# A change to a kernel

A Trainium2 kernel in Tile for eight cores. Each change is traced through the code before it is run; then its result is given, and at the end why.

## The inputs

From the reference program:

~~~python
kernel_name = 'mk_xattn_ffn_d1_seqx_r2_36c7b2'
~~~

The reference program's inputs, by name, type and shape, before any split over the cores:

~~~text
x: bfloat16 [32, 100, 512]
ctx_1024: bfloat16 [32, 722, 512]
L0_xattn_WQ: bfloat16 [512, 512]
L0_xattn_WK: bfloat16 [512, 512]
L0_xattn_WV: bfloat16 [512, 512]
L0_xattn_Wfc: bfloat16 [512, 512]
L0_xattn_bfc: bfloat16 [512]
L0_ffn_gate_w: bfloat16 [16, 512]
L0_ffn_Wg: bfloat16 [16, 1024, 512]
L0_ffn_Wu: bfloat16 [16, 1024, 512]
L0_ffn_Wd: bfloat16 [16, 512, 1024]
L0_ffn_Ws_g: bfloat16 [1024, 512]
L0_ffn_Ws_u: bfloat16 [1024, 512]
L0_ffn_Ws_d: bfloat16 [512, 1024]
~~~

## The kernel

This version passes the check below.

~~~python
import concourse.bass as bass
import concourse.tile as tile
from concourse import mybir
from concourse.masks import make_identity
from concourse.replica_groups import get_cc_xor_peer_info
BF = mybir.dt.bfloat16
F32 = mybir.dt.float32
ALU = mybir.AluOpType
ACT = mybir.ActivationFunctionType
AX = mybir.AxisListType.X
P = 128
NB = 4
T = 100
D = 512
DC = D // P
H = 16
DK = 32
E = 16
EL = 2
F = 1024
FC = F // P
CAP = 12
NT = NB * T
R = 8
SL = NB * CAP
NEG = -1e30
GROUP = [list(range(8))]
SEGS = [(0, 0, 0, 12, 0), (1, 0, 12, 4, 0), (1, 1, 0, 8, 4), (2, 1, 8, 8, 0), (2, 2, 0, 4, 8), (3, 2, 4, 12, 0)]
BLOCKS = {0: [0], 1: [0, 1], 2: [1, 2], 3: [2]}
def input_shard_spec():
    ax = ("core_a", "core_b", "hbm")
    return {
        "x": (ax, None, None),
        "ctx_1024": (ax, None, None),
        "L0_ffn_Wg": (ax, None, None),
        "L0_ffn_Wu": (ax, None, None),
        "L0_ffn_Wd": (ax, None, None),
    }
def kernel(tc, ins, outs):
    nc = tc.nc
    out = outs[0]
    x, ctx = ins["x"], ins["ctx_1024"]
    from contextlib import ExitStack
    es = ExitStack()
    with es:
        cp = es.enter_context(tc.tile_pool(name="const", bufs=1))
        wp = es.enter_context(tc.tile_pool(name="wts", bufs=1))
        ap = es.enter_context(tc.tile_pool(name="acts", bufs=1))
        sp = es.enter_context(tc.tile_pool(name="small", bufs=4))
        tp = es.enter_context(tc.tile_pool(name="tmp", bufs=3))
        att = ExitStack()
        aw = att.enter_context(tc.tile_pool(name="att", bufs=1))
        at = att.enter_context(tc.tile_pool(name="attmp", bufs=2))
        pp = es.enter_context(tc.tile_pool(name="ps", bufs=3, space=bass.MemoryType.PSUM))
        def ps(tag, shape, dt=F32):
            return pp.tile(shape, dt, name="ps_" + tag, tag=tag, bufs={"s": 2, "t": 2, "m": 2, "d": 2}[tag])
        xt = aw.tile([T, NB, D], BF, name="xt")
        ct = aw.tile([T, NB, D], BF, name="ct")
        bfc = cp.tile([T, D], BF, name="bfc")
        gw = cp.tile([E, D], BF, name="gw")
        for g in range(2):
            bs = slice(2 * g, 2 * g + 2)
            nc.sync.dma_start(out=xt[:, bs, :], in_=x[bs, :, :].rearrange("b t d -> t b d"))
            nc.scalar.dma_start(out=ct[:, bs, :], in_=ctx[bs, 0:T, :].rearrange("b t d -> t b d"))
        def wload(name, src, rows, cols, wp=wp):
            t = wp.tile([P, cols // P, rows], BF, name=name)
            nc.sync.dma_start_transpose(out=t[:], in_=src)
            return t
        nc.scalar.dma_start(out=gw[:], in_=ins["L0_ffn_gate_w"][:, :])
        wk = aw.tile([P, DC, D], BF, name="wk")
        for g in range(2):
            os_ = slice(g * D // 2, (g + 1) * D // 2)
            nc.sync.dma_start_transpose(out=wk[:, :, os_], in_=ins["L0_xattn_WK"][os_, :])
        wq = wload("wq", ins["L0_xattn_WQ"][:, :], D, D, aw)
        wv = wload("wv", ins["L0_xattn_WV"][:, :], D, D, aw)
        nc.scalar.dma_start(out=bfc[:], in_=ins["L0_xattn_bfc"][:].unsqueeze(0).to_broadcast([T, D]))
        wfc = wload("wfc", ins["L0_xattn_Wfc"][:, :], D, D, aw)
        wsg = wload("wsg", ins["L0_ffn_Ws_g"][:, :], F, D)
        wsu = wload("wsu", ins["L0_ffn_Ws_u"][:, :], F, D)
        wsd = wload("wsd", ins["L0_ffn_Ws_d"][:, :], D, F)
        wg, wu, wd = [], [], []
        for e in range(EL):
            wg.append(wload("wg%d" % e, ins["L0_ffn_Wg"][e, :, :], F, D))
            wu.append(wload("wu%d" % e, ins["L0_ffn_Wu"][e, :, :], F, D))
        for e in range(EL):
            wd.append(wload("wd%d" % e, ins["L0_ffn_Wd"][e, :, :], D, F))
        zero = cp.tile([P, D], BF, name="zero")
        nc.vector.memset(zero[:].bitcast(F32), 0.0)
        ident = cp.tile([P, P], BF, name="ident")
        make_identity(nc, ident[:])
        mask = cp.tile([T, 4, T], BF, name="mask")
        nc.gpsimd.memset(mask[:], 0.0)
        nc.gpsimd.affine_select(out=mask[:], in_=mask[:], compare_op=ALU.is_ge, fill=NEG, base=0,
                                pattern=[[0, 4], [-1, T]], channel_multiplier=1)
        nhalf = cp.tile([T, NB], F32, name="nhalf")
        nc.vector.memset(nhalf[:], -0.5)
        onesP = cp.tile([P, T], F32, name="onesP")
        nc.vector.memset(onesP[:], 1.0)
        def stats(src, mv):
            st = sp.tile([T, 6], F32, name="st")
            nc.vector.bn_stats(st[:], src)
            nc.vector.bn_aggr(mv, st[:])
        def rstd_of(var, r, n):
            nc.gpsimd.tensor_scalar(r, var, 1e-5, None, op0=ALU.add)
            nc.gpsimd.tensor_tensor(r, r, nhalf[:, :n], op=ALU.pow)
        man = ExitStack()
        man.enter_context(tc.manual_schedule(engines={mybir.EngineType.PE, mybir.EngineType.DVE, mybir.EngineType.Activation,
                                             mybir.EngineType.Pool}))
        kz = aw.tile([P, DC, 4, NT], BF, name="kz")
        for o in range(DC):
            (nc.vector if o < 2 else nc.gpsimd).memset(kz[:, o, :, :].bitcast(F32), 0.0)
        va = aw.tile([T, NB, H, DK + 1], BF, name="va")
        nc.gpsimd.memset(va[:, :, :, DK:DK + 1], 1.0)
        identf = cp.tile([P, P], F32, name="identf")
        make_identity(nc, identf[:])
        kT = aw.tile([P, DC, NT], BF, name="kT")
        qT = aw.tile([P, DC, NT], BF, name="qT")
        xT = aw.tile([P, DC, NT], BF, name="xT")
        cT = aw.tile([P, DC, NT], BF, name="cT")
        def warm(n, tag="s"):
            pz = ps(tag, [P, D])
            for _ in range(n):
                nc.tensor.matmul(pz[:], zero[:, 0:P], zero[:], start=True, stop=True)
        warm(8)
        for b in range(NB):
            pc = ps("t", [P, DC, T], BF)
            for c in range(DC):
                nc.tensor.transpose(pc[:, c, :], ct[:, b, c * P:(c + 1) * P], ident[:T, :T])
            nc.scalar.copy(cT[:, :, b * T:(b + 1) * T], pc[:])
        mv1 = cp.tile([T, NB, 2], F32, name="mv1")
        rs1 = []
        def kz_copy(o):
            for i in range(4):
                s = slice(32 * i, 32 * i + 32)
                nc.vector.tensor_copy(kz[s, o, i, :], kT[s, o, :])
        def stats1(g):
            for b in (2 * g, 2 * g + 1):
                stats(xt[:, b, :], mv1[:, b, :])
            r = sp.tile([T, 2], F32, name="rstd2")
            rstd_of(mv1[:, 2 * g:2 * g + 2, 1], r[:], 2)
            rs1.append(r)
        def norm1(b):
            xn = at.tile([T, D], BF, name="xn", bufs=4)
            nc.vector.tensor_scalar(xn[:], xt[:, b, :], mv1[:, b, 0:1], rs1[b // 2][:, b % 2:b % 2 + 1],
                                    op0=ALU.subtract, op1=ALU.mult)
            return xn
        def tr1(b, xn):
            px = ps("t", [P, DC, T], BF)
            for c in range(DC):
                nc.tensor.transpose(px[:, c, :], xn[:, c * P:(c + 1) * P], ident[:T, :T])
            (nc.scalar.copy if b % 2 else nc.vector.tensor_copy)(xT[:, :, b * T:(b + 1) * T], px[:])
        pvs = {}
        def st_v(b, half):
            if half == 0:
                pvs[b] = ps("d", [T, D])
            pv = pvs[b]
            for c in (2 * half, 2 * half + 1):
                nc.tensor.matmul(pv[:], cT[:, c, b * T:(b + 1) * T], wv[:, c, :], start=c == 0, stop=c == DC - 1)
            if half:
                (nc.vector.tensor_copy if b < 2 else nc.scalar.copy)(
                    va[:, b, :, 0:DK], pv[:].rearrange("p (h k) -> p h k", k=DK))
        gwT = cp.tile([P, DC, E], F32, name="gwT")
        gsum = cp.tile([T, E], F32, name="gsum")
        pg = ps("d", [P, DC, E], BF)
        for c in range(DC):
            nc.tensor.transpose(pg[:, c, :], gw[:, c * P:(c + 1) * P], ident[:E, :E])
        stats1(0)
        stats1(1)
        nc.vector.tensor_copy(gwT[:], pg[:])
        xn = [norm1(b) for b in range(NB)]
        for o in range(DC):
            pk = ps("m", [P, NT])
            for c in range(DC):
                nc.tensor.matmul(pk[:], wk[:, c, o * P:(o + 1) * P], cT[:, c, :], start=c == 0, stop=c == DC - 1)
            nc.scalar.copy(kT[:, o, :], pk[:])
            if o in (1, 2):
                tr1(2 * o - 2, xn[2 * o - 2])
                tr1(2 * o - 1, xn[2 * o - 1])
        for o in range(DC):
            kz_copy(o)
        for o in range(DC):
            pq = ps("m", [P, NT])
            for c in range(DC):
                nc.tensor.matmul(pq[:], wq[:, c, o * P:(o + 1) * P], xT[:, c, :], start=c == 0, stop=c == DC - 1)
            nc.scalar.mul(qT[:, o, :], pq[:], DK ** -0.5)
        x1 = ap.tile([T, NB, D], F32, name="x1")
        for b in range(NB):
            nc.gpsimd.tensor_tensor(x1[:, b, :], xt[:, b, :], bfc[:], op=ALU.add)
        ones = cp.tile([NB * E, T], F32, name="ones")
        nc.gpsimd.memset(ones[:], 1.0)
        jv = cp.tile([T, CAP], F32, name="jv")
        nc.gpsimd.iota(jv[:], pattern=[[1, CAP]], base=1, channel_multiplier=0, allow_small_or_imprecise_dtypes=True)
        wmat = ap.tile([T, NB, 2, EL, R, 16], BF, name="wmat")
        nc.gpsimd.memset(wmat[:].rearrange("p b k e r i -> p (b k e r i)").bitcast(F32), 0.0)
        hh = ap.tile([T, NB, D], BF, name="hh")
        hT = ap.tile([P, DC, NT], BF, name="hT")
        lg = ap.tile([T, NB, E], F32, name="lg")
        pex, pTs, yns, yTs, zs, rsb = {}, {}, {}, {}, {}, {}
        def st_a(b, o):
            bs = slice(b * T, (b + 1) * T)
            if o == 0:
                pex[b] = at.tile([T, H, T], BF, name="pex")
            s_ps = ps("s", [T, 4, T])
            nc.tensor.matmul(s_ps[:], ident[:T, :T], mask[:], start=True, stop=False)
            nc.tensor.matmul(s_ps[:], qT[:, o, bs], kz[:, o, :, bs], start=False, stop=True)
            nm = sp.tile([T, 4], F32, name="nm")
            nc.vector.tensor_reduce(nm[:], s_ps[:], axis=AX, op=ALU.max, negate=True)
            for i in range(4):
                nc.scalar.activation(pex[b][:, 4 * o + i, :], s_ps[:, i, :], ACT.Exp, bias=nm[:, i:i + 1])
        def st_b(b, g):
            if g == 0:
                pTs[b] = at.tile([T, H, T], BF, name="pT")
            pt = ps("t", [T, 8, T], BF)
            for h in range(8):
                nc.tensor.transpose(pt[:, h, :], pex[b][:, 8 * g + h, :], ident[:T, :T])
            nc.vector.tensor_copy(pTs[b][:, 8 * g:8 * g + 8, :], pt[:])
        def st_c(b, g):
            if g == 0:
                yns[b] = at.tile([T, H, DK], BF, name="yn")
            py = ps("m", [T, 8, DK + 1])
            for h in range(8):
                nc.tensor.matmul(py[:, h, :], pTs[b][:, 8 * g + h, :], va[:, b, 8 * g + h, :], start=True, stop=True)
            ri = sp.tile([T, 8], F32, name="ri")
            nc.vector.reciprocal(ri[:], py[:, :, DK])
            nc.vector.tensor_tensor(yns[b][:, 8 * g:8 * g + 8, :], py[:, :, 0:DK],
                                    ri[:].unsqueeze(2).to_broadcast([T, 8, DK]), op=ALU.mult)
        def st_d0(b, halves=(0, 1)):
            if halves[0] == 0:
                yTs[b] = ps("d", [P, DC, T], BF), at.tile([P, DC, T], BF, name="yT")
            pyT, yT = yTs[b]
            ynf = yns[b][:].rearrange("p h k -> p (h k)")
            cs = slice(2 * halves[0], 2 * halves[-1] + 2)
            for c in range(DC)[cs]:
                nc.tensor.transpose(pyT[:, c, :], ynf[:, c * P:(c + 1) * P], ident[:T, :T])
            (nc.scalar.copy if b >= 2 else nc.vector.tensor_copy)(yT[:, cs, :], pyT[:, cs, :])
        def st_fc(b, halves=(0, 1), tag="d"):
            if halves[0] == 0:
                rsb[b] = ps(tag, [T, D])
            for c in range(DC)[2 * halves[0]:2 * halves[-1] + 2]:
                nc.tensor.matmul(rsb[b][:], yTs[b][1][:, c, :], wfc[:, c, :], start=c == 0, stop=c == DC - 1)
        def st_x1(b):
            nc.vector.tensor_tensor(x1[:, b, :], rsb[b][:], x1[:, b, :], op=ALU.add)
        mv2 = cp.tile([T, NB, 2], F32, name="mv2")
        r2 = cp.tile([T, NB], F32, name="r2")
        def st_stat(b):
            stats(x1[:, b, :], mv2[:, b, :])
            rstd_of(mv2[:, b, 1:2], r2[:, b:b + 1], 1)
        nb2 = cp.tile([T, NB], F32, name="nb2")
        def st_nb(b):
            nc.gpsimd.tensor_scalar(nb2[:, b:b + 1], mv2[:, b, 0:1], r2[:, b:b + 1], -1.0, op0=ALU.mult, op1=ALU.mult)
        def st_ln(b):
            nc.scalar.activation(hh[:, b, :], x1[:, b, :], ACT.Identity, bias=nb2[:, b:b + 1], scale=r2[:, b:b + 1])
        def st_x1T(b, tag):
            pxT = ps(tag, [P, DC, T])
            for c in range(DC):
                nc.tensor.transpose(pxT[:, c, :], x1[:, b, c * P:(c + 1) * P], identf[:T, :T])
            zs[b] = at.tile([P, DC, T], F32, name="x1T", bufs=4)
            nc.scalar.copy(zs[b][:], pxT[:])
        def st_lg(b, tag):
            pgl = ps(tag, [T, E])
            for c in range(DC):
                nc.tensor.matmul(pgl[:], zs[b][:, c, :], gwT[:, c, :], start=c == 0, stop=c == DC - 1)
            rsb[b] = pgl
        def st_lgd(b):
            nc.vector.scalar_tensor_tensor(lg[:, b, :], gsum[:], mv2[:, b, 0:1], rsb[b][:], op0=ALU.mult, op1=ALU.subtract)
        def st_hT(b):
            ph = ps("t", [P, DC, T], BF)
            for c in range(DC):
                nc.tensor.transpose(ph[:, c, :], hh[:, b, c * P:(c + 1) * P], ident[:T, :T])
            nc.scalar.copy(hT[:, :, b * T:(b + 1) * T], ph[:])
        def st_gsum():
            pg = ps("t", [T, E])
            for c in range(DC):
                nc.tensor.matmul(pg[:], onesP[:], gwT[:, c, :], start=c == 0, stop=c == DC - 1)
            nc.vector.tensor_copy(gsum[:], pg[:])
        hs = ap.tile([P, FC, NT], BF, name="hs")
        todo = [(pair, f, i) for pair in range(2) for f in range(FC) for i in range(2)]
        pend_a, pend_d, cur = [], [], {}
        def up_pe(n):
            for _ in range(min(n, len(todo))):
                pair, f, i = todo.pop(0)
                ts = slice(pair * 2 * T, pair * 2 * T + 2 * T)
                fs = slice(f * P, (f + 1) * P)
                if i == 0:
                    cur[0] = ps("sm"[f % 2], [P, 2, 2 * T])
                gu = cur[0]
                w = (wsg, wsu)[i]
                for c in range(DC):
                    nc.tensor.matmul(gu[:, i, :], w[:, c, fs], hT[:, c, ts], start=c == 0, stop=c == DC - 1)
                if i:
                    pend_a.append((hs[:, f, ts], gu))
        def up_act(n):
            for _ in range(min(n, len(pend_a))):
                dst, gu = pend_a.pop(0)
                ga = tp.tile([P, 2 * T], BF, name="gs", bufs=5)
                nc.scalar.activation(ga[:], gu[:, 0, :], ACT.Gelu)
                pend_d.append((dst, ga, gu))
        def up_dve(n):
            for _ in range(min(n, len(pend_d))):
                dst, ga, gu = pend_d.pop(0)
                nc.vector.tensor_tensor(dst, ga[:], gu[:, 1, :], op=ALU.mult)
        def up_pool(n):
            for _ in range(min(n, len(pend_a))):
                up_act(1)
                dst, ga, gu = pend_d.pop(0)
                ub = tp.tile([P, 2 * T], BF, name="ub", bufs=2)
                nc.scalar.copy(ub[:], gu[:, 1, :])
                nc.gpsimd.tensor_tensor(dst, ga[:], ub[:], op=ALU.mult)
        def up(n):
            for _ in range(n):
                up_pe(2)
                up_act(1)
                up_dve(1)
        NU = 2 * NB
        for k in range(NU):
            b, odd = divmod(k, 2)
            st_a(b, 2 * odd)
            if k < NB:
                st_v(k, 0)
            if k >= 5 and odd:
                st_fc(b - 2, (0,))
            if k >= 6 and not odd:
                st_x1(b - 3)
            if k >= 1:
                st_b((k - 1) // 2, (k - 1) % 2)
            if k >= 4 and not odd:
                st_d0(b - 2)
            st_a(b, 2 * odd + 1)
            if k >= 2:
                st_c((k - 2) // 2, odd)
            if k < NB:
                st_v(k, 1)
            if k >= 5 and odd:
                st_fc(b - 2, (1,))
            if k == 0:
                st_gsum()
            if k >= 6 and not odd:
                st_x1T(b - 3, "d")
        st_lg(0, "s")
        st_c(3, 0)
        st_d0(2)
        st_x1(1)
        st_b(3, 1)
        st_d0(3, (0,))
        st_fc(2, tag="s")
        st_stat(0)
        st_nb(0)
        st_c(3, 1)
        st_x1T(1, "m")
        st_fc(3, (0,))
        st_d0(3, (1,))
        st_x1(2)
        st_lgd(0)
        st_ln(0)
        st_lg(1, "m")
        st_stat(1)
        st_nb(1)
        st_fc(3, (1,))
        st_x1T(2, "s")
        st_x1(3)
        warm(2, "t")
        st_hT(0)
        st_ln(1)
        st_stat(3)
        st_x1T(3, "t")
        st_lg(2, "s")
        st_stat(2)
        st_lgd(1)
        st_lgd(2)
        st_hT(1)
        st_lg(3, "m")
        st_lgd(3)
        st_nb(2)
        st_nb(3)
        st_ln(2)
        nc.vector.tensor_tensor(lg[:], lg[:], r2[:].unsqueeze(2).to_broadcast([T, NB, E]), op=ALU.mult)
        m = sp.tile([T, NB], F32, name="m")
        nc.vector.tensor_reduce(m[:], lg[:], axis=AX, op=ALU.min)
        nc.vector.tensor_tensor(lg[:], lg[:], m[:].unsqueeze(2).to_broadcast([T, NB, E]), op=ALU.subtract)
        ex = ap.tile([T, NB, E], F32, name="ex")
        nc.scalar.activation(ex[:], lg[:], ACT.Exp, scale=-1.0)
        up_pe(6)
        sm = sp.tile([T, NB], F32, name="sm")
        nc.vector.tensor_reduce(sm[:], ex[:], axis=AX, op=ALU.add)
        rs = sp.tile([T, NB], F32, name="rs")
        nc.vector.reciprocal(rs[:], sm[:])
        sc = ap.tile([T, NB, E], F32, name="sc")
        nc.vector.tensor_tensor(sc[:], ex[:], rs[:].unsqueeze(2).to_broadcast([T, NB, E]), op=ALU.mult)
        NE = NB * E
        pst = ps("t", [NE, T])
        nc.tensor.transpose(pst[:], sc[:].rearrange("p b e -> p (b e)"), identf[:T, :T])
        scT = ap.tile([NE, T], F32, name="scT")
        nc.vector.tensor_copy(scT[:], pst[:])
        m8a = sp.tile([NE, 8], F32, name="m8a")
        nc.vector.max(m8a[:], scT[:])
        sc2 = ap.tile([NE, T], F32, name="sc2")
        nc.vector.match_replace(sc2[:], m8a[:], scT[:], -1.0)
        up_pe(2)
        up_pool(2)
        up_pe(4)
        st_ln(3)
        up_pool(1)
        m8b = sp.tile([NE, 8], F32, name="m8b")
        nc.vector.max(m8b[:], sc2[:])
        maskT = ap.tile([NE, T], F32, name="maskT")
        nc.vector.tensor_scalar(maskT[:], scT[:], m8b[:, 3:4], None, op0=ALU.is_ge)
        posT = ap.tile([NE, T], F32, name="posT")
        nc.vector.tensor_tensor_scan(posT[:], ones[:], maskT[:], 0.0, op0=ALU.mult, op1=ALU.add)
        mposT = ap.tile([NE, T], BF, name="mposT")
        nc.vector.tensor_tensor(mposT[:], posT[:], maskT[:], op=ALU.mult)
        pmp = ps("t", [T, NE], BF)
        nc.tensor.transpose(pmp[:], mposT[:], ident[:NE, :NE])
        st_hT(2)
        up_pe(2)
        up_pool(1)
        st_hT(3)
        oh = ap.tile([T, NB, E, CAP], BF, name="oh")
        snd = ap.tile([P, R, EL, DC, NB, CAP], BF, name="snd")
        rcv = ap.tile([P, R, EL, DC, SL], BF, name="rcv")
        for b in range(NB):
            nc.vector.tensor_tensor(oh[:, b, :, :], pmp[:, b * E:(b + 1) * E].unsqueeze(2).to_broadcast([T, E, CAP]),
                                    jv[:].unsqueeze(1).to_broadcast([T, E, CAP]), op=ALU.is_equal)
        for b in range(NB):
            for c2 in range(2):
                pd = ps("td"[c2], [P, 2, E * CAP])
                for c in range(2):
                    cc_ = 2 * c2 + c
                    nc.tensor.matmul(pd[:, c, :], hh[:, b, cc_ * P:(cc_ + 1) * P],
                                     oh[:, b, :, :].rearrange("p e j -> p (e j)"), start=True, stop=True)
                dst = snd[:, :, :, 2 * c2:2 * c2 + 2, b, :].rearrange("p s e c j -> p c (s e) j")
                src = pd[:].rearrange("p c (s j) -> p c s j", j=CAP)
                if c2 or b == 3:
                    nc.scalar.copy(dst, src)
                else:
                    nc.vector.tensor_copy(dst, src)
            if b % 2:
                up_pe(2)
        up_act(2)
        up_dve(2)
        att.close()
        fp = es.enter_context(tc.tile_pool(name="ffn", bufs=1))
        flat = rcv[:].rearrange("p r e c s -> p r (e c s)")
        with tc.collective(replica_groups=GROUP, shared_outs=[flat], sems=1) as cc:
            (sem0,) = cc.sems
            cc.remote_dma_broadcast_einops(flat, snd[:].rearrange("p r e c b j -> p r (e c b j)"),
                                           remote_sem=sem0, rearrange="R p S f -> S p R f")
            wT = ap.tile([P, EL, 6, T], BF, name="wT")
            blk = {}
            n = 0
            for b in range(NB):
                for kk, k in enumerate(BLOCKS[b]):
                    blk[(b, k)] = n
                    n += 1
            for (b, k, i0, ni, j0) in SEGS:
                kk = BLOCKS[b].index(k)
                for e in range(EL):
                    nc.gpsimd.tensor_tensor(
                        wmat[:, b, kk, e, :, i0:i0 + ni],
                        oh[:, b, :, j0:j0 + ni].rearrange("p (r e) j -> p e r j", e=EL)[:, e, :, :],
                        sc[:, b, :].rearrange("p (r e) -> p e r", e=EL)[:, e, :].unsqueeze(2).to_broadcast([T, R, ni]),
                        op=ALU.mult)
            up_act(4)
            up_dve(4)
            up(2 * FC)
            assert not todo and not pend_a and not pend_d
            for e in range(EL):
                pw = ps("t", [P, 6, T], BF)
                for (b, k), n in blk.items():
                    kk = BLOCKS[b].index(k)
                    nc.tensor.transpose(pw[:, n, :], wmat[:, b, kk, e, :, :].rearrange("p r i -> p (r i)"), ident[:T, :T])
                nc.vector.tensor_copy(wT[:, e, :, :], pw[:])
            man.close()
            cc.wait_inc(sem0, 16, acquire=[rcv[:]])
        eos = [fp.tile([P, EL, D], BF, name="eos%d" % k) for k in range(3)]
        eor = [fp.tile([P, EL, D], BF, name="eor%d" % k) for k in range(3)]
        pieces = [(0, 0, D), (1, 0, D), (2, 0, 256), (2, 256, D), (3, 0, 256), (3, 256, D)]
        fin = [fp.tile([T, hi - lo], BF, name="fin%d_%d" % (b, lo)) for b, lo, hi in pieces]
        gat = [fp.tile([T, R, hi - lo], BF, name="gat%d_%d" % (b, lo)) for b, lo, hi in pieces]
        shared = [t[:] for t in eor] + [t[:] for t in gat]
        with tc.collective(replica_groups=GROUP, shared_outs=shared, sems=4 + len(pieces)) as cc:
            sem = list(cc.sems)
            def expert_up(e, k0, k1):
                nk = k1 - k0
                n = R * 16 * nk
                for f in range(FC):
                    fs = slice(f * P, (f + 1) * P)
                    g_ps, u_ps = ps("s", [P, n]), ps("m", [P, n])
                    for o_ps, w in ((g_ps, wg[e]), (u_ps, wu[e])):
                        for c in range(DC):
                            nc.tensor.matmul(o_ps[:], w[:, c, fs], rcv[:, :, e, c, 16 * k0:16 * k1],
                                             start=c == 0, stop=c == DC - 1)
                    ga = tp.tile([P, NT], BF, name="ga")
                    nc.scalar.activation(ga[:, :n], g_ps[:], ACT.Gelu)
                    nc.vector.tensor_tensor(
                        he[e][:, f, k0:k1, :, :].rearrange("p k r i -> p r k i"),
                        ga[:, :n].rearrange("p (r k i) -> p r k i", r=R, k=nk),
                        u_ps[:].rearrange("p (r k i) -> p r k i", r=R, k=nk), op=ALU.mult)
            def shared_down(b, po, cols):
                for f in range(FC):
                    nc.tensor.matmul(po[:, cols], hs[:, f, b * T:(b + 1) * T], wsd[:, f, cols], start=f == 0,
                                     stop=b < 2 and f == FC - 1)
            he = [fp.tile([P, FC, 3, R, 16], BF, name="he%d" % e) for e in range(EL)]
            def shared(b):
                po = ps("d", [T, D])
                shared_down(b, po, slice(0, D))
                nc.vector.tensor_tensor(x1[:, b, :], po[:], x1[:, b, :], op=ALU.add)
            def expert_down(k):
                for e in range(EL):
                    pe2 = ps("t", [P, D])
                    for f in range(FC):
                        nc.tensor.matmul(pe2[:], he[e][:, f, k, :, :].rearrange("p r i -> p (r i)"), wd[e][:, f, :],
                                         start=f == 0, stop=f == FC - 1)
                    if e:
                        nc.scalar.copy(eos[k][:, e, :], pe2[:])
                    else:
                        nc.vector.tensor_copy(eos[k][:, e, :], pe2[:])
                cc.remote_dma_broadcast_einops(
                    eor[k][:].rearrange("p e d -> p (e d)"), eos[k][:].rearrange("p e d -> p (e d)"),
                    remote_sem=sem[k], rearrange="R (S p) f -> S (R p) f")
                cc.wait_inc(sem[k], 16, acquire=[eor[k][:]])
            ov = out.rearrange("(r b) t d -> b t r d", b=NB)
            pos = {}
            def combine(q):
                b, cols = pieces[q][0], slice(*pieces[q][1:])
                if b < 2:
                    pos[q] = ps("d", [T, D])
                last = (BLOCKS[b][-1], EL - 1)
                first = (BLOCKS[b][0], 0)
                for k in BLOCKS[b]:
                    for e in range(EL):
                        nc.tensor.matmul(pos[q][:, cols], wT[:, e, blk[(b, k)], :], eor[k][:, e, cols],
                                         start=b < 2 and (k, e) == first, stop=(k, e) == last)
                nc.vector.tensor_tensor(fin[q][:], pos[q][:, cols], x1[:, b, cols], op=ALU.add)
                peers = [get_cc_xor_peer_info(r, xor_bit=r) for r in range(1, R)]
                total = sum(bin(p.peer_dma_mask).count("1") for p in peers)
                for arm in tc.SwitchCoreId([mybir.EngineType.Pool, mybir.EngineType.SP, mybir.EngineType.Activation], n=128):
                    r = arm.logical % R
                    if r:
                        peer = get_cc_xor_peer_info(arm.logical, xor_bit=r)
                        cc.remote_dma(gat[q][:, r, :], fin[q][:], remote_sem=sem[3 + q], pid=peer.peer_pid,
                                      routing_id=peer.peer_routing_id, dma_engine_mask=peer.peer_dma_mask, local_sem=sem[-1])
                        if q == len(fin) - 1:
                            cc.wait_inc(sem[-1], len(fin) * bin(peer.peer_dma_mask).count("1"),
                                        acquire_for_writing=[f[:] for f in fin], block_collective=True)
                    else:
                        nc.scalar.dma_start(out=ov[b][:, 0, cols], in_=fin[q][:])
                        cc.wait_inc(sem[3 + q], total, acquire=[gat[q][:]])
                        nc.sync.dma_start(out=ov[b][:, 1:R, cols], in_=gat[q][:, 1:R, :])
            shared(0)
            for e in range(EL):
                expert_up(e, 0, 2)
            expert_down(0)
            expert_down(1)
            shared(1)
            expert_up(0, 2, 3)
            combine(0)
            combine(1)
            expert_up(1, 2, 3)
            expert_down(2)
            man2 = ExitStack()
            man2.enter_context(tc.manual_schedule(engines={mybir.EngineType.PE, mybir.EngineType.DVE}))
            for q, tag in zip(range(2, 6), "smdm"):
                pos[q] = ps(tag, [T, D])
                shared_down(pieces[q][0], pos[q], slice(*pieces[q][1:]))
                if q == 3:
                    combine(2)
                if q >= 3:
                    combine(q)
            man2.close()
~~~

## The check

Each version is built for the chip and then run in the instruction-level simulator with its race detector on. The run must end, and the outputs must be finite and agree with the reference within bounds. A version can fail by a data race, a semaphore race, a deadlock, NaN or inf, wrong values, a read of memory that it has not written, or a refusal by the build. The simulator fills memory that was never written with NaN and refuses most reads of bytes that still belong to an earlier tile. Tile gives a tile its slot at its first write; tiles of one tag take their slots in the order in which the code first writes them, while other ready work may be reordered; a deadlock over slots is found when the kernel is built.

## Change 1, to the kernel above

~~~diff
--- before.py
+++ after.py
@@ -53,7 +53,7 @@
         at = att.enter_context(tc.tile_pool(name="attmp", bufs=2))
         pp = es.enter_context(tc.tile_pool(name="ps", bufs=3, space=bass.MemoryType.PSUM))
         def ps(tag, shape, dt=F32):
-            return pp.tile(shape, dt, name="ps_" + tag, tag=tag, bufs={"s": 2, "t": 2, "m": 2, "d": 2}[tag])
+            return pp.tile(shape, dt, name="ps_" + tag, tag=tag, bufs={"s": 4, "t": 2, "m": 1, "d": 1}[tag])
         xt = aw.tile([T, NB, D], BF, name="xt")
         ct = aw.tile([T, NB, D], BF, name="ct")
         bfc = cp.tile([T, D], BF, name="bfc")
@@ -106,11 +106,9 @@
         man = ExitStack()
         man.enter_context(tc.manual_schedule(engines={mybir.EngineType.PE, mybir.EngineType.DVE, mybir.EngineType.Activation,
                                              mybir.EngineType.Pool}))
-        kz = aw.tile([P, DC, 4, NT], BF, name="kz")
-        for o in range(DC):
-            (nc.vector if o < 2 else nc.gpsimd).memset(kz[:, o, :, :].bitcast(F32), 0.0)
-        va = aw.tile([T, NB, H, DK + 1], BF, name="va")
-        nc.gpsimd.memset(va[:, :, :, DK:DK + 1], 1.0)
+        va = aw.tile([T, NB, H, DK], BF, name="va")
+        ones32 = aw.tile([T, DK], BF, name="ones32")
+        nc.gpsimd.memset(ones32[:], 1.0)
         identf = cp.tile([P, P], F32, name="identf")
         make_identity(nc, identf[:])
         kT = aw.tile([P, DC, NT], BF, name="kT")
@@ -129,10 +127,6 @@
             nc.scalar.copy(cT[:, :, b * T:(b + 1) * T], pc[:])
         mv1 = cp.tile([T, NB, 2], F32, name="mv1")
         rs1 = []
-        def kz_copy(o):
-            for i in range(4):
-                s = slice(32 * i, 32 * i + 32)
-                nc.vector.tensor_copy(kz[s, o, i, :], kT[s, o, :])
         def stats1(g):
             for b in (2 * g, 2 * g + 1):
                 stats(xt[:, b, :], mv1[:, b, :])
@@ -149,6 +143,8 @@
             for c in range(DC):
                 nc.tensor.transpose(px[:, c, :], xn[:, c * P:(c + 1) * P], ident[:T, :T])
             (nc.scalar.copy if b % 2 else nc.vector.tensor_copy)(xT[:, :, b * T:(b + 1) * T], px[:])
+        def head(w, c, h):
+            return w[:, c, h * DK:(h + 1) * DK]
         pvs = {}
         def st_v(b, half):
             if half == 0:
@@ -158,7 +154,7 @@
                 nc.tensor.matmul(pv[:], cT[:, c, b * T:(b + 1) * T], wv[:, c, :], start=c == 0, stop=c == DC - 1)
             if half:
                 (nc.vector.tensor_copy if b < 2 else nc.scalar.copy)(
-                    va[:, b, :, 0:DK], pv[:].rearrange("p (h k) -> p h k", k=DK))
+                    va[:, b, :, :], pv[:].rearrange("p (h k) -> p h k", k=DK))
         gwT = cp.tile([P, DC, E], F32, name="gwT")
         gsum = cp.tile([T, E], F32, name="gsum")
         pg = ps("d", [P, DC, E], BF)
@@ -169,19 +165,19 @@
         nc.vector.tensor_copy(gwT[:], pg[:])
         xn = [norm1(b) for b in range(NB)]
         for o in range(DC):
-            pk = ps("m", [P, NT])
-            for c in range(DC):
-                nc.tensor.matmul(pk[:], wk[:, c, o * P:(o + 1) * P], cT[:, c, :], start=c == 0, stop=c == DC - 1)
+            pk = ps("s", [P, NT])
+            for c in range(DC):
+                for i in range(4):
+                    nc.tensor.matmul(pk[32 * i:32 * i + 32, :], head(wk, c, 4 * i + o), cT[:, c, :], start=c == 0, stop=c == DC - 1)
             nc.scalar.copy(kT[:, o, :], pk[:])
             if o in (1, 2):
                 tr1(2 * o - 2, xn[2 * o - 2])
                 tr1(2 * o - 1, xn[2 * o - 1])
         for o in range(DC):
-            kz_copy(o)
-        for o in range(DC):
-            pq = ps("m", [P, NT])
-            for c in range(DC):
-                nc.tensor.matmul(pq[:], wq[:, c, o * P:(o + 1) * P], xT[:, c, :], start=c == 0, stop=c == DC - 1)
+            pq = ps("s", [P, NT])
+            for c in range(DC):
+                for i in range(4):
+                    nc.tensor.matmul(pq[32 * i:32 * i + 32, :], head(wq, c, 4 * i + o), xT[:, c, :], start=c == 0, stop=c == DC - 1)
             nc.scalar.mul(qT[:, o, :], pq[:], DK ** -0.5)
         x1 = ap.tile([T, NB, D], F32, name="x1")
         for b in range(NB):
@@ -195,18 +191,23 @@
         hh = ap.tile([T, NB, D], BF, name="hh")
         hT = ap.tile([P, DC, NT], BF, name="hT")
         lg = ap.tile([T, NB, E], F32, name="lg")
-        pex, pTs, yns, yTs, zs, rsb = {}, {}, {}, {}, {}, {}
-        def st_a(b, o):
+        pex, pTs, yTs, zs, rsb = {}, {}, {}, {}, {}
+        def st_a(b, g):
             bs = slice(b * T, (b + 1) * T)
-            if o == 0:
+            if g == 0:
                 pex[b] = at.tile([T, H, T], BF, name="pex")
-            s_ps = ps("s", [T, 4, T])
-            nc.tensor.matmul(s_ps[:], ident[:T, :T], mask[:], start=True, stop=False)
-            nc.tensor.matmul(s_ps[:], qT[:, o, bs], kz[:, o, :, bs], start=False, stop=True)
-            nm = sp.tile([T, 4], F32, name="nm")
-            nc.vector.tensor_reduce(nm[:], s_ps[:], axis=AX, op=ALU.max, negate=True)
-            for i in range(4):
-                nc.scalar.activation(pex[b][:, 4 * o + i, :], s_ps[:, i, :], ACT.Exp, bias=nm[:, i:i + 1])
+            s_ps = [ps("s", [T, 4, T]) for _ in range(2)]
+            for i2 in range(2):
+                nc.tensor.matmul(s_ps[i2][:], ident[:T, :T], mask[:], start=True, stop=False)
+            for o in range(DC):
+                for i2 in range(2):
+                    rows = slice(64 * g + 32 * i2, 64 * g + 32 * i2 + 32)
+                    nc.tensor.matmul(s_ps[i2][:, o, :], qT[rows, o, bs], kT[rows, o, bs], start=False, stop=o == DC - 1)
+            for i2 in range(2):
+                nm = sp.tile([T, 4], F32, name="nm")
+                nc.vector.tensor_reduce(nm[:], s_ps[i2][:], axis=AX, op=ALU.max, negate=True)
+                for o in range(4):
+                    nc.scalar.activation(pex[b][:, 8 * g + 4 * i2 + o, :], s_ps[i2][:, o, :], ACT.Exp, bias=nm[:, o:o + 1])
         def st_b(b, g):
             if g == 0:
                 pTs[b] = at.tile([T, H, T], BF, name="pT")
@@ -216,28 +217,22 @@
             nc.vector.tensor_copy(pTs[b][:, 8 * g:8 * g + 8, :], pt[:])
         def st_c(b, g):
             if g == 0:
-                yns[b] = at.tile([T, H, DK], BF, name="yn")
-            py = ps("m", [T, 8, DK + 1])
-            for h in range(8):
-                nc.tensor.matmul(py[:, h, :], pTs[b][:, 8 * g + h, :], va[:, b, 8 * g + h, :], start=True, stop=True)
-            ri = sp.tile([T, 8], F32, name="ri")
-            nc.vector.reciprocal(ri[:], py[:, :, DK])
-            nc.vector.tensor_tensor(yns[b][:, 8 * g:8 * g + 8, :], py[:, :, 0:DK],
-                                    ri[:].unsqueeze(2).to_broadcast([T, 8, DK]), op=ALU.mult)
-        def st_d0(b, halves=(0, 1)):
-            if halves[0] == 0:
-                yTs[b] = ps("d", [P, DC, T], BF), at.tile([P, DC, T], BF, name="yT")
-            pyT, yT = yTs[b]
-            ynf = yns[b][:].rearrange("p h k -> p (h k)")
-            cs = slice(2 * halves[0], 2 * halves[-1] + 2)
-            for c in range(DC)[cs]:
-                nc.tensor.transpose(pyT[:, c, :], ynf[:, c * P:(c + 1) * P], ident[:T, :T])
-            (nc.scalar.copy if b >= 2 else nc.vector.tensor_copy)(yT[:, cs, :], pyT[:, cs, :])
+                yTs[b] = at.tile([P, DC, T], BF, name="yT")
+            py = ps("m", [P, 2, 2, T])
+            for w in range(2):
+                for o in range(2):
+                    for j in range(4):
+                        h = 8 * g + 4 * o + j
+                        nc.tensor.matmul(py[32 * j:32 * j + 32, w, o, :], ones32[:] if w else va[:, b, h, :],
+                                         pTs[b][:, h, :], start=True, stop=True)
+            ri = at.tile([P, 2, T], F32, name="ri")
+            nc.vector.reciprocal(ri[:], py[:, 1, :, :])
+            nc.vector.tensor_tensor(yTs[b][:, 2 * g:2 * g + 2, :], py[:, 0, :, :], ri[:], op=ALU.mult)
         def st_fc(b, halves=(0, 1), tag="d"):
             if halves[0] == 0:
                 rsb[b] = ps(tag, [T, D])
             for c in range(DC)[2 * halves[0]:2 * halves[-1] + 2]:
-                nc.tensor.matmul(rsb[b][:], yTs[b][1][:, c, :], wfc[:, c, :], start=c == 0, stop=c == DC - 1)
+                nc.tensor.matmul(rsb[b][:], yTs[b][:, c, :], wfc[:, c, :], start=c == 0, stop=c == DC - 1)
         def st_x1(b):
             nc.vector.tensor_tensor(x1[:, b, :], rsb[b][:], x1[:, b, :], op=ALU.add)
         mv2 = cp.tile([T, NB, 2], F32, name="mv2")
@@ -282,7 +277,7 @@
                 ts = slice(pair * 2 * T, pair * 2 * T + 2 * T)
                 fs = slice(f * P, (f + 1) * P)
                 if i == 0:
-                    cur[0] = ps("sm"[f % 2], [P, 2, 2 * T])
+                    cur[0] = ps("s", [P, 2, 2 * T])
                 gu = cur[0]
                 w = (wsg, wsu)[i]
                 for c in range(DC):
@@ -314,56 +309,48 @@
         NU = 2 * NB
         for k in range(NU):
             b, odd = divmod(k, 2)
-            st_a(b, 2 * odd)
+            st_a(b, odd)
             if k < NB:
                 st_v(k, 0)
+            if k >= 4 and not odd:
+                st_fc(b - 2, (0,))
             if k >= 5 and odd:
-                st_fc(b - 2, (0,))
-            if k >= 6 and not odd:
-                st_x1(b - 3)
+                st_x1(b - 2)
             if k >= 1:
                 st_b((k - 1) // 2, (k - 1) % 2)
+            if k < NB:
+                st_v(k, 1)
             if k >= 4 and not odd:
-                st_d0(b - 2)
-            st_a(b, 2 * odd + 1)
+                st_fc(b - 2, (1,))
             if k >= 2:
                 st_c((k - 2) // 2, odd)
-            if k < NB:
-                st_v(k, 1)
-            if k >= 5 and odd:
-                st_fc(b - 2, (1,))
             if k == 0:
                 st_gsum()
-            if k >= 6 and not odd:
-                st_x1T(b - 3, "d")
+            if k >= 5 and odd:
+                st_x1T(b - 2, "d")
         st_lg(0, "s")
-        st_c(3, 0)
-        st_d0(2)
-        st_x1(1)
+        st_fc(2)
         st_b(3, 1)
-        st_d0(3, (0,))
-        st_fc(2, tag="s")
         st_stat(0)
         st_nb(0)
+        st_x1(2)
+        st_c(3, 0)
+        st_lg(1, "s")
+        st_x1T(2, "s")
         st_c(3, 1)
-        st_x1T(1, "m")
-        st_fc(3, (0,))
-        st_d0(3, (1,))
-        st_x1(2)
+        st_fc(3, (0,), tag="s")
         st_lgd(0)
         st_ln(0)
-        st_lg(1, "m")
         st_stat(1)
         st_nb(1)
         st_fc(3, (1,))
-        st_x1T(2, "s")
         st_x1(3)
         warm(2, "t")
         st_hT(0)
         st_ln(1)
-        st_stat(3)
         st_x1T(3, "t")
         st_lg(2, "s")
+        st_stat(3)
         st_stat(2)
         st_lgd(1)
         st_lgd(2)
@@ -422,7 +409,7 @@
                                     jv[:].unsqueeze(1).to_broadcast([T, E, CAP]), op=ALU.is_equal)
         for b in range(NB):
             for c2 in range(2):
-                pd = ps("td"[c2], [P, 2, E * CAP])
+                pd = ps("ts"[c2], [P, 2, E * CAP])
                 for c in range(2):
                     cc_ = 2 * c2 + c
                     nc.tensor.matmul(pd[:, c, :], hh[:, b, cc_ * P:(cc_ + 1) * P],
@@ -484,7 +471,7 @@
                 n = R * 16 * nk
                 for f in range(FC):
                     fs = slice(f * P, (f + 1) * P)
-                    g_ps, u_ps = ps("s", [P, n]), ps("m", [P, n])
+                    g_ps, u_ps = ps("s", [P, n]), ps("s", [P, n])
                     for o_ps, w in ((g_ps, wg[e]), (u_ps, wu[e])):
                         for c in range(DC):
                             nc.tensor.matmul(o_ps[:], w[:, c, fs], rcv[:, :, e, c, 16 * k0:16 * k1],
@@ -501,7 +488,7 @@
                                      stop=b < 2 and f == FC - 1)
             he = [fp.tile([P, FC, 3, R, 16], BF, name="he%d" % e) for e in range(EL)]
             def shared(b):
-                po = ps("d", [T, D])
+                po = ps("m", [T, D])
                 shared_down(b, po, slice(0, D))
                 nc.vector.tensor_tensor(x1[:, b, :], po[:], x1[:, b, :], op=ALU.add)
             def expert_down(k):
@@ -559,7 +546,7 @@
             expert_down(2)
             man2 = ExitStack()
             man2.enter_context(tc.manual_schedule(engines={mybir.EngineType.PE, mybir.EngineType.DVE}))
-            for q, tag in zip(range(2, 6), "smdm"):
+            for q, tag in zip(range(2, 6), "smds"):
                 pos[q] = ps(tag, [T, D])
                 shared_down(pieces[q][0], pos[q], slice(*pieces[q][1:]))
                 if q == 3:
~~~

### Trace

1. Hunks, in order.
- `ps`: slots per tag go from 2/2/2/2 to s 4, t 2, m 1, d 1; still eight banks.
- `kz` and its memsets go; `va` loses its ones column; `ones32` [100, 32] BF is new.
- `kz_copy` goes; `head(w, c, h)` picks 32 columns.
- `va` copy: destination is now all of `va[:, b, :, :]`.
- `pk`, `pq`: tag m to s, four 32-row outputs each, heads `4 * i + o`.
- `st_a`: two `s` tiles per call, 32-row contractions.
- `st_c`: writes `yTs` directly; `yns` and `st_d0` go. `st_fc` reads `yTs[b]`.
- `up_pe`: every tile in `s` instead of alternating s and m.
- Main loop and tail reordered, `st_x1T(1)` moved to d.
- `pd`: `"td"` becomes `"ts"`.
- `expert_up`: both tiles in s. `shared`: m. Last piece tag: s.

2. Projection. `pk[32 * i:32 * i + 32, :]` has stationary `wk[:, c, (4i+o)*32 : +32]`, [128, 32], moving [128, 400]; 1600 bytes, one bank. Can interleaving four groups in one bank lose sums? The Trainium skill's PSUM page says a first-matmul clear covers the bank times the quadrants written. Each i is its own quadrant, so the clear for i=1 leaves i=0 alone. The column position 96 is among the allowed starts. Closed.

3. Head layout. Row 32i, chunk o of `kT` holds head 4i+o. `st_a(b, g)` takes rows 64g+32*i2, so head 8g+4*i2+o, and writes `pex[b][:, 8 * g + 4 * i2 + o, :]`. For g=1, i2=1, o=3 this is 15, rows 96:128. Both operands start on the same partition. Agrees.

4. Do different row tiles meet in one bank in `st_a`? `s_ps[0]` receives only rows 64g and `s_ps[1]` only rows 64g+32, each tile having its own bank. The mask matmul (100 rows) precedes both in order and spans the array's row groups that the later tiles use. The mask opens with `start=True` on all 400 columns, setting their bits; the four o slices then add. The last slice carries the stop. Sums are right.

5. `st_c`. `py` [128, 2, 2, 100] F32 is 1600 bytes. h = 8g+4o+j goes to partitions 32j, column block o; `yT` chunk 2g+o, row 32j+d is feature 32h+d, which matches `wfc`. No group accumulates, so repeated clears do no harm. `ones32` gives the denominator on all 32 rows. Each DVE instruction has at most one PSUM input. Each partition of `ri` is written by the reciprocal before the multiply. Closed.

6. Slots of d (one) in the main loop. `pg` is read by the `gwT` copy before `st_v(0, 0)`. k=4: `st_fc(0)`; k=5: `st_x1(0)` then `st_x1T(0, "d")`; k=6: `st_fc(1)`; k=7: `st_x1(1)`, `st_x1T(1, "d")`; then `st_fc(2)`, read by `st_x1(2)`. Each reader precedes the next first write. `st_c(0, 1)` runs at k=3, before `st_fc(0, (0,))` at k=4. Closed.

7. Slots of s in the tail: `st_lg(0)`, `st_lg(1)`, `st_x1T(2)`, `st_fc(3)`, then `st_lg(2)`. The fifth needs a release; `st_lgd(0)` is written before `st_lg(2)` and needs only the first tile, `gsum` and `mv2`. All are read by `st_lgd(2)`, so four slots are free before the up tiles. `st_lg(3, "m")` follows the last `st_c`. Closed.

8. Up tiles, called u0, u1 and so on, all in s now.
- `up_pe(6)`: u0, u1, u2. `up_pe(2)`: u3. Four slots full.
- `up_pool(2)` consumes u0, u1 with `Gelu` and the scalar copy. `up_pe(4)`: u4, u5.
- `up_pool(1)`: u2. After `st_hT(2)`, `up_pe(2)`: u6. `up_pool(1)`: u3.
On entry to the dispatch loop u4, u5, u6 are live and one slot is free.

9. Dispatch loop, c2=1 tiles in s. b=0: `pd` takes the free slot; `nc.scalar.copy(dst, src)` frees it. b=1: `pd` can reuse it if slots come from a free pool, and the copy frees it. Then `if b % 2: up_pe(2)` writes u7. Live in s: u4, u5, u6, u7, all four slots.

10. Is there any release before b=2, c2=1? The readers of u4 are `nc.scalar.activation(ga[:], gu[:, 0, :], ACT.Gelu)` and the DVE multiply, issued only by `up_act(2)` and `up_dve(2)`, after the whole loop. So the first write of the b=2 `pd` in s waits for that Gelu. A wait on later program text is not by itself fatal: ACT could run ahead of PE. But ACT is among the engines of `tc.manual_schedule`, and its order has the copy of this very `pd` (`if c2 or b == 3`) before `up_act(2)`. The chain is: PE matmul into `pd` waits for a slot; the slot waits for Gelu of u4..u7; Gelu stands behind the ACT copy of `pd`; that copy waits for the PE matmul. It is a cycle. If slots were instead taken in rotation, b=1 would already wait on u4 with the same cycle.

11. Checked against the former tags: `pd` was in t and d, while u4..u7 sat two in s and two in m. Only u8, after b=3, had to wait on u4, with no ACT copy of a later PE result in front of the Gelu. The count therefore resolves: the old code has a forward wait and no cycle.

12. Remaining places. `expert_up` takes two s tiles per f, freed by ACT and DVE. `shared` uses m, read at once. Pieces 2 to 5 use s, m, d, s, with `combine` of 0 and 1 in d already read. No further fault is seen. SBUF loses `kz`, so space shrinks.

13. Weighing. Arithmetic, layouts and bank use hold. The slot cycle at the b=2 dispatch tile follows from the written order of PE and ACT and does not depend on timing. The forecast is a deadlock over the four slots of tag s, found when the kernel is built.

Verdict before the run: it deadlocks (chance of passing: 6 in 100).

### Result

The version deadlocked.

~~~text
concourse.bass_interp.DeadlockException: Deadlock detected!
Tile ps_m_1637 (needed by I-1638, InstMatmult from kernel.py::487) is waiting for a slot of tag 'm' of pool 'ps' (bufs=1); all of that tag's slots are held by ps_m_1375.
Tile ps_s_1193 (needed by I-1194, InstMatmult from kernel.py::415) is waiting for a slot of tag 's' of pool 'ps' (bufs=4); all of that tag's slots are held by ps_s_1097, ps_s_1106, ps_s_1137, ps_s_1180.
If the tiles on a line above must be live at the same time, raise bufs= for their tag or give some of them another tag.
Core 0, ins I-1195, InstMatmult from kernel.py::415 deadlocked waiting for instruction I-1194, InstMatmult from kernel.py::415 to start in instruction I-1195
Core 0, ins I-1196, InstTensorCopy from kernel.py::420 deadlocked waiting for instruction I-1194, InstMatmult from kernel.py::415 to complete in instruction I-1196
Core 0, ins I-1196, InstTensorCopy from kernel.py::420 deadlocked waiting for instruction I-1195, InstMatmult from kernel.py::415 to complete in instruction I-1196
Core 0, ins I-1198, InstMatmult from kernel.py::415 deadlocked waiting for instruction I-1195, InstMatmult from kernel.py::415 to start in instruction I-1198
Core 0, ins I-1200, InstTensorCopy from kernel.py::420 deadlocked waiting for instruction I-1196, InstTensorCopy from kernel.py::420 to start in instruction I-1200
Core 0, ins I-1202, InstMatmult from kernel.py::415 deadlocked waiting for instruction I-1194, Ins
~~~

## Trying a fix

Step 10 found this fault: `ps_s_1193` is the b=2, c2=1 `pd`, its four holders are u4 to u7, and copy I-1196 waits on matmul I-1194. The `ps_m` line is likely only `shared(1)` behind `shared(0)`, which lacks later `hs` columns. Tag d is idle here.

~~~diff
--- before.py
+++ after.py
@@ -410,5 +410,5 @@
         for b in range(NB):
             for c2 in range(2):
-                pd = ps("ts"[c2], [P, 2, E * CAP])
+                pd = ps("td"[c2], [P, 2, E * CAP])
                 for c in range(2):
                     cc_ = 2 * c2 + c
~~~

With `pd` in t and d, u4 to u7 may fill s. Only u8 waits, after the last `pd`, and no copy before the Gelu of u4 needs it. The single d slot is freed by each scalar copy; its last user was `st_fc(2)`, its next is `combine(0)`. The bank total stays eight. The remaining risk is a fault in the narrow matmuls or the late single-slot tiles that the deadlock hid. Chance of passing: 85 in 100.

The patched version passed the check.

The pass confirms that tag `d` for the c2=1 `pd` cures the fault for the check; the patched version was not run on a chip. It undoes one line of the change, giving up the four-slot tag there: each `pd` in the single `d` slot waits for the previous copy. "Only u8 waits" holds for up tiles inside the dispatch loop. Moving `up_pe(2)` from b=1 behind the loop is another place, untested.

## Why change 1 failed

An engine that keeps its written order cannot release a slot by a later instruction while an earlier instruction of its own waits for that slot, directly or through another engine. Here the rule follows from the written order under `tc.manual_schedule` and from the waits in the message. The printed part of the message shows `pd`, its matmuls and its copy; that the Gelu stands behind the copy comes from the code. Before the change, the `td` tags kept every `pd` out of the slots of the up tiles, so a full set of waiting up tiles could not hold back a `pd` that an ACT copy needed.

On a chip. The build stops while the instructions are being ordered, so no program exists and nothing reaches a chip.

The trace in hindsight. Step 10 decided it, on the count of steps 8 and 9, and found the real cycle. Step 9 left open whether slots come from a free pool, and step 10 covered rotation as well. The result supports the pool reading: the `s` tile named is the b=2 one, not the b=1 one, and all four of its holders fit up tiles. The pass of the patched version settles the doubts on bank sharing in `pk` and `st_a` and the `st_c` layout for the simulator only; the doubt on the single `m` and `d` slots is settled when the kernel is built. The trace did not foresee the line on tag `m`; the patched version passes with that tag untouched, which fits a wait that merely followed from the first.

To carry over. When a short-lived PSUM tile moves to a tag that also holds tiles awaiting later work, count the live slots at each first write under manual scheduling. Then check that the instruction releasing a slot does not stand, on its own engine, behind the reader of the waiting tile or another instruction that depends on that tile.
